# A change to a kernel

A Trainium2 kernel in raw Bass. Each change is traced through the code before it is run; then its result is given, and at the end why.

## The inputs

From the reference program:

~~~python
kernel_name = 'mk_adaln_d1_jaxref_r8_b8add2'
~~~

The reference program's inputs, by name, type and shape:

~~~text
L0_attn_x: float32 [8, 512, 128]
L0_attn_W_in: float32 [256, 128]
L0_attn_conv_w: float32 [128, 3]
L0_attn_W_x: float32 [96, 128]
L0_attn_W_dt: float32 [128, 64]
L0_attn_b_dt: float32 [128]
L0_attn_A_log: float32 [128, 16]
L0_attn_D_param: float32 [128]
L0_attn_W_C: float32 [128, 16]
L0_attn_W_out: float32 [128, 128]
L0_ffn_gate_w: float32 [2, 128]
L0_ffn_w1: float32 [2, 128, 512]
L0_ffn_b1: float32 [2, 512]
L0_ffn_w2: float32 [2, 512, 128]
L0_ffn_b2: float32 [2, 128]
L0_ffn_sw1: float32 [128, 512]
L0_ffn_sb1: float32 [512]
L0_ffn_sw2: float32 [512, 128]
L0_ffn_sb2: float32 [128]
L0_c: float32 [8, 128]
L0_wmod: float32 [128, 768]
~~~

## The kernel

This version passes the check below. Parts that the changes do not touch are left out, as marked.

~~~python
from contextlib import ExitStack
import numpy as np
import concourse.bass as bass
from concourse import mybir
FP32 = mybir.dt.float32
FP32R = mybir.dt.float32r
BF16 = mybir.dt.bfloat16
ALU = mybir.AluOpType
ACT = mybir.ActivationFunctionType
AX = mybir.AxisListType.X
BATCH, T, D = 8, 512, 128
STATES, RANK, HIDDEN, EXPERTS = 16, 64, 512, 2
NETS = EXPERTS + 1
CHUNKS = T // 128
HCH = HIDDEN // 128
TILES = NETS * HCH
PER_UNIT = 2
UNITS = STATES // PER_UNIT
ADDS = UNITS - 1
HALF = 32
LN_EPS, DT_EPS, GATE_FLOOR = 1e-5, 1e-5, 0.25
RING = 4
G_RING = 3
COLS = {}
# ... lines 25 to 29 left out
N_COLS = _at
SLOT_TILES = [[2], [3, 4], [5], [6, 7], [8], [9, 10], [11], [0, 1]]
MASK_AFTER = SLOT_TILES[0][-1]
assert MASK_AFTER < HCH - 1 and sorted(sum(SLOT_TILES, [])) == list(range(TILES))
MISC_ORDER = [("c", -1), ("o", -1), ("dt", 1), ("x2t", -1), ("b", 1), ("xn2t", -1), ("gate", -1)]
def adaln_kernel(nc, x, xT, cols, wsq, wmod, wlow, w1, w2, sel, ident, outT):
    ctx = ExitStack()
    with ctx:
        def sb(name, shape, dt=FP32):
            return ctx.enter_context(nc.sbuf_tensor(name, shape, dt))
        def sem(name):
            return ctx.enter_context(nc.semaphore(name))
        cols_sb = sb("cols_sb", [128, N_COLS])
        wsq_sb = sb("wsq_sb", [128, 4 * D])
        wmod_sb = sb("wmod_sb", [128, 6 * D])
        wlow_sb = sb("wlow_sb", [RANK, 4 * D])
        w1_sb = sb("w1_sb", [128, NETS, HIDDEN])
        w2_sb = sb("w2_sb", [128, NETS, HCH, D])
        sel_in = sb("sel_in", [128, STATES])
        ident_sb = sb("ident_sb", [128, 128])
        ident_bf = sb("ident_bf", [128, 128], BF16)
        sel_sb = sb("sel_sb", [128, STATES, 128], FP32R)
        m_dt = sb("m_dt", [128, D])
        m_c = sb("m_c", [128, D])
        a_pos = sb("a_pos", [128, STATES])
        a_neg = sb("a_neg", [128, STATES])
        b2_sum = sb("b2_sum", [128, 1])
        b2_gb = sb("b2_gb", [128, BATCH])
        c_silu = sb("c_silu", [128, BATCH])
        mod = sb("mod", [128, 6, BATCH])
        g_sign = sb("g_sign", [128, 2, BATCH])
        g_size = sb("g_size", [128, 2, BATCH])
        ones_col = sb("ones_col", [128, 1])
        half_neg = sb("half_neg", [128, BATCH * CHUNKS])
        eps_row = sb("eps_row", [128, CHUNKS])
        def col(name, i=0, n=1):
            return cols_sb[:, COLS[name][0] + i:COLS[name][0] + i + n]
        w_xc, w_z = wsq_sb[:, 0:D], wsq_sb[:, D:2 * D]
# ... lines 68 to 85 left out
        x2_norm, x2_tok = x_norm[:, 0], x_tok[:, 0]
# ... lines 87 to 90 left out
        dt_abs = sb("dt_abs", [128, T])
        dt_log = sb("dt_log", [128, T])
        dt_pos = sb("dt_pos", [128, T])
        x2_two = sb("x2_two", [128, 2, CHUNKS, 128])
        b_stats = sb("b_stats", [128, CHUNKS, 6])
        b_mv = sb("b_mv", [128, CHUNKS, 2])
        b_var = sb("b_var", [128, CHUNKS])
        b_rstd = sb("b_rstd", [128, CHUNKS])
        mean_two = sb("mean_two", [128, CHUNKS])
        neg_mean = sb("neg_mean", [128, CHUNKS])
        b_shift = sb("b_shift", [128, CHUNKS])
        h2 = sb("h2", [128, NETS, T])
        g_max = sb("g_max", [128, CHUNKS])
        g_sub = sb("g_sub", [128, CHUNKS, EXPERTS])
        g_exp = sb("g_exp", [128, CHUNKS, EXPERTS])
        g_den = sb("g_den", [128, CHUNKS])
        g_inv = sb("g_inv", [128, CHUNKS])
        g_prob = sb("g_prob", [128, CHUNKS, EXPERTS])
        g_first = sb("g_first", [128, CHUNKS], BF16)
        g_ring = sb("g_ring", [128, G_RING, T])
        net_sb = sb("net_sb", [128, T])
        out_sb = sb("out_sb", [128, T])
        bank = ctx.enter_context(nc.psum_tensor("bank", [128, 8, 512], FP32))
        misc = bank[:, 7, :]
        net_out = bank[:, 6, :]
        ld_cols, ld_wsq, ld_wmod, ld_wlow = sem("ld_cols"), sem("ld_wsq"), sem("ld_wmod"), sem("ld_wlow")
        ld_w1, ld_w2, ld_sel, ld_ident, ld_xT = sem("ld_w1"), sem("ld_w2"), sem("ld_sel"), sem("ld_ident"), sem("ld_xT")
        ld_x = [sem("ld_x_0"), sem("ld_x_1"), sem("ld_x_2_3"), sem("ld_x_4_5"), sem("ld_x_6_7")]
        consts_set, sel_done, ident_done, cond_done = sem("consts_set"), sem("sel_done"), sem("ident_done"), sem("cond_done")
        mod_mm, low_mm, mod_done, low_done = sem("mod_mm"), sem("low_mm"), sem("mod_done"), sem("low_done")
# ... lines 121 to 124 left out
        a_xt_done, a_h_done = sem("a_xt_done"), sem("a_h_done")
        xc_mm, z_mm, conv_mid, conv_done = sem("xc_mm"), sem("z_mm"), sem("conv_mid"), sem("conv_done")
        zs_done, xs_done = sem("zs_done"), sem("xs_done")
        b_mm, b_hi, b_lo, dt_mm = sem("b_mm"), sem("b_hi"), sem("b_lo"), sem("dt_mm")
        dt_act, dt_relu, dt_done, u_done = sem("dt_act"), sem("dt_relu"), sem("dt_done"), sem("u_done")
        b_cast, decay_done, bu_done, scan_done = sem("b_cast"), sem("decay_done"), sem("bu_done"), sem("scan_done")
        units_added, sum_done = sem("units_added"), sem("sum_done")
        c_mm, cs_done, y_done, o_mm, attn_done, x2_done = (sem("c_mm"), sem("cs_done"), sem("y_done"), sem("o_mm"),
                                                           sem("attn_done"), sem("x2_done"))
        x2t_mm, b_stats_done, b_mv_done = sem("x2t_mm"), sem("b_stats_done"), sem("b_mv_done")
        x2_tok_done = sem("x2_tok_done")
        b_var_done, b_rstd_done, b_norm_done = sem("b_var_done"), sem("b_rstd_done"), sem("b_norm_done")
        xn2t_mm, h2_done = sem("xn2t_mm"), sem("h2_done")
        gate_mm, gate_dve, gate_exp = sem("gate_mm"), sem("gate_dve"), sem("gate_exp")
        mask_mm, first_done, second_done = sem("mask_mm"), sem("first_done"), sem("second_done")
        net_scaled = sem("net_scaled")
        hid_mm, hid_done, net_mm = sem("hid_mm"), sem("hid_done"), sem("net_mm")
        out_done, stored = sem("out_done"), sem("stored")
        MISC_FREED = {"b": (b_lo, 1, 1), "gate": (gate_dve, 6, 2), "c": (cs_done, 1, 1), "o": (attn_done, 1, 1),
                      "dt": (dt_act, 3, 1), "x2t": (x2_tok_done, 1, 1),
                      "xn2t": (h2_done, 1, 1)}
        def seq(tile, b):
            return tile[:, bass.ds(b * T, T)]
        def settled(eng):
            eng.wait_ge(consts_set, 4)
        def hidden_bank(parity, t):
            return bank[:, 4 + (parity + t + (t > MASK_AFTER)) % 2]
        def mask_bank(parity):
            return bank[:, 4 + (parity + MASK_AFTER + 1) % 2]
        def units_released(i, k):
            k -= RING
            if k < 0:
                i, k = i - 1, k + UNITS
            return ADDS * i + max(k, 1)
        def stages(i):
            if not isinstance(i, int):
                return dict.fromkeys(("prepare", "scan", "mix", "experts"), True)
            return {n: 0 <= i + o < BATCH for n, o in
                    (("prepare", 1), ("scan", 0), ("mix", -1), ("experts", -2))}
        FIRST_LOOPED, END_LOOPED = 3, BATCH - 1
        GROUPS = [(0, 1), (1, 2), (2, 4), (4, 6), (6, 8)]
        assert GROUPS[-1][1] == BATCH
        def run_steps(eng, step):
            for i in range(FIRST_LOOPED):
                step(i, i % 2)
            with eng.Fori(0, (END_LOOPED - FIRST_LOOPED) // 2) as q:
                for half in range(2):
                    step(FIRST_LOOPED + half + 2 * q, (FIRST_LOOPED + half) % 2)
            for i in range(END_LOOPED, BATCH + 2):
                step(i, i % 2)
        block = ctx.enter_context(nc.Block())
        @block.sync
        def _(sp):
            x_v = x.rearrange("b (c p) d -> p b c d", p=128)
            for (first, end), loaded in zip(GROUPS, ld_x):
                sp.dma_start(x_tok[:, first:end], x_v[:, first:end]).then_inc(loaded, 16)
                if first == 0:
                    sp.dma_start(ident_sb[:], ident).then_inc(ld_ident, 16)
                    sp.dma_start(wsq_sb[:], wsq).then_inc(ld_wsq, 16)
            sp.dma_start(wlow_sb[:], wlow).then_inc(ld_wlow, 16)
            sp.dma_start(x_res[:], xT).then_inc(ld_xT, 16)
            sp.dma_start(w1_sb[:], w1).then_inc(ld_w1, 16)
            sp.dma_start(w2_sb[:], w2).then_inc(ld_w2, 16)
            with sp.Fori(0, BATCH) as b:
                sp.wait_ge(out_done, b + 1)
                sp.dma_start(outT[:, bass.ds(b * T, T)], out_sb[:]).then_inc(stored, 16)
            sp.wait_ge(stored, 16 * BATCH)
        @block.tensor
        def _(pe):
            pe.wait_ge(ld_wmod, 16)
            pe.wait_ge(cond_done, 1)
            for m in range(6):
                last = nc.tensor.matmul(bank[:, 2, m * BATCH:(m + 1) * BATCH], wmod_sb[:, m * D:(m + 1) * D], c_silu[:],
                                        start=True, stop=True)
            last.then_inc(mod_mm, 1)
            def transposes(b, par, normalised, count):
                pe.wait_ge(normalised, count)
                if not isinstance(b, int) or b >= 2:
                    pe.wait_ge(a_h_done, b - 1)
                for c in range(CHUNKS):
                    last = nc.tensor.transpose(bank[:, 4 + par, c * 128:(c + 1) * 128], x_norm[:, par, c], ident_sb[:])
                last.then_inc(a_xt_done, 1)
            def project(b, par):
                pe.wait_ge(a_h_done, b + 1)
                if not isinstance(b, int) or b >= 2:
                    pe.wait_ge(conv_done, 2 * b - 2)
                nc.tensor.matmul(bank[:, 6 + par], w_xc, h1[:, par], start=True, stop=True).then_inc(xc_mm, 1)
                if not isinstance(b, int) or b >= 2:
                    pe.wait_ge(zs_done, b - 1)
                nc.tensor.matmul(bank[:, par], w_z, h1[:, par], start=True, stop=True).then_inc(z_mm, 1)
            pe.wait_ge(ld_ident, 16)
            transposes(0, 0, a_norm_done, CHUNKS)
            pe.wait_ge(ld_wlow, 16)
            nc.tensor.matmul(bank[:, 3, 0:D], wlow_sb[:, 0:D], wlow_sb[:, D:2 * D], start=True, stop=True)
            nc.tensor.matmul(bank[:, 3, D:2 * D], wlow_sb[:, 2 * D:3 * D], wlow_sb[:, 3 * D:4 * D],
                             start=True, stop=True).then_inc(low_mm, 1)
            pe.wait_ge(ld_wsq, 16)
            transposes(1, 1, a_norm_done, 2 * CHUNKS)
            project(0, 0)
            def pair(q):
                b = 2 * q + 1
                transposes(b + 1, 0, a_norm_done, CHUNKS * (q + 3))
                project(b, 1)
                transposes(b + 2, 1, a_norm_pool, 2 * (q + 1))
                project(b + 1, 0)
            with pe.Fori(0, BATCH // 2 - 2) as q:
                pair(q)
            pe.wait_ge(mod_done, 1)
            pe.wait_ge(low_done, 2)
            pe.wait_ge(xs_done, 1)
            nc.tensor.matmul(bank[:, 2], w_b, seq(xs_all, 0), start=True, stop=True).then_inc(b_mm, 1)
            nc.tensor.matmul(bank[:, 3], m_dt[:], seq(xs_all, 0), start=True, stop=True).then_inc(dt_mm, 1)
            pair(BATCH // 2 - 2)
            project(BATCH - 1, 1)
            pe.wait_ge(zs_done, BATCH)
            pe.wait_ge(dt_relu, 1)
            pe.wait_ge(dt_act, 1)
            pe.wait_ge(sel_done, 1)
            pe.wait_ge(ident_done, 1)
            pe.wait_ge(ld_w1, 16)
            pe.wait_ge(ld_w2, 16)
            def misc_free(user, i):
                names = [n for n, _ in MISC_ORDER]
                at = names.index(user)
                if isinstance(i, int):
                    for n, (name, o) in enumerate(MISC_ORDER):
                        done = min(max(i + o + (n < at), 0), BATCH)
                        if done and name != user:
                            s, per, read = MISC_FREED[name]
                            pe.wait_ge(s, per * (done - 1) + read)
                else:
                    name, o = MISC_ORDER[at - 1]
                    s, per, read = MISC_FREED[name]
                    pe.wait_ge(s, per * (i + o - (at == 0)) + read)
            def step(i, par):
                on = stages(i)
                p, j, f = i + 1, i - 1, i - 2
                def hidden(b, parity, t):
                    if t == 0:
                        pe.wait_ge(h2_done, b + 1)
                    if t == min(HCH, MASK_AFTER + 2):
                        pe.wait_ge(first_done, b + 1)
                    if t == 2 * HCH:
                        pe.wait_ge(second_done, b + 1)
                    n = TILES * b + t - (t != MASK_AFTER + 1)
                    if not isinstance(b, int) or n > 0:
                        pe.wait_ge(hid_done, n)
                    e, m = divmod(t, HCH)
                    nc.tensor.matmul(hidden_bank(parity, t), w1_sb[:, e, m * 128:(m + 1) * 128], h2[:, e],
                                     start=True, stop=True).then_inc(hid_mm, 1)
                def output(b, t):
                    e, m = divmod(t, HCH)
                    if t == 0 and (not isinstance(b, int) or b > 0):
                        pe.wait_ge(net_scaled, b)
                    pe.wait_ge(hid_done, TILES * b + t + 1)
                    nc.tensor.matmul(net_out, w2_sb[:, e, m], g_ring[:, t % G_RING],
                                     start=(t == 0), stop=(t == TILES - 1)).then_inc(net_mm, 1)
                def experts_tiles(b, parity, k):
                    for t in SLOT_TILES[k]:
                        hidden(b, parity, t)
                        if t:
                            output(b, t - 1)
                    if t == TILES - 1:
                        output(b, t)
                for k in range(UNITS):
                    if on["scan"]:
# ... lines 291 to 295 left out
                        for s in range(PER_UNIT):
                            last = nc.tensor.matmul(bank[:, PER_UNIT * (k % 2) + s], sel_sb[:, PER_UNIT * k + s],
                                                    b_two[:, par], start=True, stop=True)
                        last.then_inc(b_cast, 1)
                    if k == 1 and on["mix"]:
                        misc_free("c", i)
                        nc.tensor.matmul(misc, m_c[:], seq(xs_all, j), start=True, stop=True).then_inc(c_mm, 1)
                    if k == 2 and on["mix"]:
                        misc_free("o", i)
                        pe.wait_ge(y_done, j + 1)
                        nc.tensor.matmul(misc, w_out, y_sb, start=True, stop=True).then_inc(o_mm, 1)
                    if k == 3 and on["prepare"]:
                        if isinstance(i, int) and i == 0:
                            pe.wait_ge(conv_done, 2 * BATCH)
                            pe.wait_ge(xs_done, BATCH)
                        misc_free("dt", i)
                        nc.tensor.matmul(misc, m_dt[:], seq(xs_all, p), start=True, stop=True).then_inc(dt_mm, 1)
                    if k == 4 and on["mix"]:
                        misc_free("x2t", i)
                        pe.wait_ge(x2_done, j + 1)
                        for c in range(CHUNKS):
                            last = nc.tensor.transpose(misc[:, c * 128:(c + 1) * 128], x2_two[:, 1 - par, c], ident_sb[:])
                        last.then_inc(x2t_mm, 1)
                    if k == 5 and on["prepare"]:
                        misc_free("b", i)
                        nc.tensor.matmul(misc, w_b, seq(xs_all, p), start=True, stop=True).then_inc(b_mm, 1)
                    if k == 7 and on["mix"]:
                        misc_free("gate", i)
                        for c in range(CHUNKS):
                            last = nc.tensor.matmul(misc[:, EXPERTS * c:EXPERTS * (c + 1)], h2[:, 0, c * 128:(c + 1) * 128],
                                                    col("gate", 0, EXPERTS), start=True, stop=True)
                        last.then_inc(gate_mm, 1)
                    if k < UNITS - 1 and on["experts"]:
                        experts_tiles(f, par, k)
                    if k == 6 and on["mix"]:
                        misc_free("xn2t", i)
                        pe.wait_ge(b_norm_done, CHUNKS * j + CHUNKS)
                        for c in range(CHUNKS):
                            last = nc.tensor.transpose(misc[:, c * 128:(c + 1) * 128], x2_norm[:, c], ident_sb[:])
                        last.then_inc(xn2t_mm, 1)
                    if k == 0 and on["experts"]:
                        pe.wait_ge(hid_done, TILES * f + MASK_AFTER)
                        pe.wait_ge(gate_dve, 6 * f + 6)
                        mask = mask_bank(par)
                        for c in range(CHUNKS):
                            last = nc.tensor.matmul(mask[:, c * 128:(c + 1) * 128],
                                                    g_first[:, c:c + 1].to_broadcast([128, 128]), ident_bf[:],
                                                    start=True, stop=True)
                        last.then_inc(mask_mm, 1)
                    if k == UNITS - 1 and on["mix"]:
                        experts_tiles(j, 1 - par, k)
            run_steps(pe, step)
        @block.scalar
        def _(act):
            act.dma_start(cols_sb[:], cols).then_inc(ld_cols, 16)
            act.dma_start(wmod_sb[:], wmod).then_inc(ld_wmod, 16)
            act.dma_start(sel_in[:], sel).then_inc(ld_sel, 16)
            act.wait_ge(ld_cols, 16)
            nc.scalar.activation(c_silu[:], col("c", 0, BATCH), ACT.Silu).then_inc(cond_done, 1)
            act.wait_ge(ld_sel, 16)
            nc.scalar.activation(sel_sb[:], sel_in[:].unsqueeze(2).to_broadcast([128, STATES, 128]), ACT.Copy).then_inc(sel_done, 1)
            def modulate(b, par):
                act.wait_ge(a_xt_done, b + 1)
                if not isinstance(b, int) or b >= 2:
                    act.wait_ge(z_mm, b - 1)
                settled(act)
                nc.scalar.activation(h1[:, par], bank[:, 4 + par], ACT.Identity, bias=mod[:, 0, bass.ds(b, 1)],
                                     scale=mod[:, 1, bass.ds(b, 1)]).then_inc(a_h_done, 1)
            def middle_tap_and_z(b, par):
                act.wait_ge(xc_mm, b + 1)
                if not isinstance(b, int) or b >= 2:
                    act.wait_ge(xs_done, b - 1)
                nc.scalar.activation(conv[:, par], bank[:, 6 + par], ACT.Copy, scale=col("conv", 1)).then_inc(conv_mid, 1)
                act.wait_ge(z_mm, b + 1)
                settled(act)
                nc.scalar.activation(seq(zs_all, b), bank[:, par], ACT.Silu).then_inc(zs_done, 1)
            def silu_conv(b, par):
                act.wait_ge(conv_done, 2 * b + 2)
                settled(act)
                nc.scalar.activation(seq(xs_all, b), conv[:, par], ACT.Silu).then_inc(xs_done, 1)
            def split_b(p, par, projected):
                act.wait_ge(b_mm, p + 1)
                nc.scalar.activation(b_two[:, par], projected, ACT.Copy).then_inc(b_hi, 1)
            def dt_parts(p, projected):
                act.wait_ge(dt_mm, p + 1)
                if not isinstance(p, int) or p > 0:
                    act.wait_ge(dt_done, p)
                nc.scalar.activation(dt_pos[:], projected, ACT.Relu, bias=col("b_dt")).then_inc(dt_relu, 1)
                nc.scalar.activation(dt_abs[:], projected, ACT.Abs, bias=col("b_dt")).then_inc(dt_act, 1)
            def dt_logarithm(p):
                act.wait_ge(dt_act, 3 * p + 1)
                nc.scalar.activation(dt_abs[:], dt_abs[:], ACT.Exp, scale=-1.0).then_inc(dt_act, 1)
                act.wait_ge(dt_act, 3 * p + 2)
                nc.scalar.activation(dt_log[:], dt_abs[:], ACT.Ln, bias=ones_col[:]).then_inc(dt_act, 1)
            def decays(i, k, par):
                if k == 0:
                    act.wait_ge(dt_done, i + 1)
                n = UNITS * i + k - RING + 1
                if not isinstance(i, int) or n > 0:
                    act.wait_ge(scan_done, n)
                for s in range(PER_UNIT):
                    n = PER_UNIT * k + s
                    last = nc.scalar.activation(a_ring[:, k % RING, s, 1:T], dt_two[:, par, 1:T], ACT.Exp,
                                                scale=a_neg[:, n:n + 1])
                last.then_inc(decay_done, 1)
            act.wait_ge(mod_done, 1)
            modulate(0, 0)
            modulate(1, 1)
            middle_tap_and_z(0, 0)
            def pair(q):
                b = 2 * q + 1
                modulate(b + 1, 0)
                middle_tap_and_z(b, 1)
                silu_conv(b - 1, 0)
                modulate(b + 2, 1)
                middle_tap_and_z(b + 1, 0)
                silu_conv(b, 1)
            with act.Fori(0, BATCH // 2 - 2) as q:
                pair(q)
            split_b(0, 0, bank[:, 2])
            pair(BATCH // 2 - 2)
            middle_tap_and_z(BATCH - 1, 1)
            silu_conv(BATCH - 2, 0)
            dt_parts(0, bank[:, 3])
            silu_conv(BATCH - 1, 1)
            nc.scalar.preload_act_table_set("natural_log_exp_and_others")
            dt_logarithm(0)
            nc.scalar.activation(a_pos[:], col("a_log", 0, STATES), ACT.Exp).then_inc(a_exp_done, 1)
            act.wait_ge(a_exp_done, 1)
            nc.scalar.activation(a_neg[:], a_pos[:], ACT.Copy, scale=-1.0).then_inc(a_done, 1)
            act.wait_ge(a_done, 1)
            act.wait_ge(consts_set, 4)
            decays(0, 0, 0)
            def step(i, par):
                on = stages(i)
                p, j, f = i + 1, i - 1, i - 2
                for k in range(UNITS):
                    if k == 7 and on["experts"]:
                        act.wait_ge(net_mm, TILES * f + TILES)
                        if not isinstance(f, int) or f > 0:
                            act.wait_ge(out_done, f)
                        settled(act)
                        nc.scalar.activation(net_sb[:], net_out, ACT.Identity, bias=b2_gb[:, bass.ds(f, 1)],
                                             scale=mod[:, 5, bass.ds(f, 1)]).then_inc(net_scaled, 1)
                    if k == 3 and on["prepare"]:
                        dt_parts(p, misc)
                    if k == 4 and on["mix"]:
                        act.wait_ge(x2t_mm, j + 1)
                        if not isinstance(j, int) or j > 0:
                            act.wait_ge(b_norm_done, CHUNKS * j)
                        nc.scalar.activation(x2_tok.rearrange("p c d -> p (c d)"), misc, ACT.Copy).then_inc(x2_tok_done, 1)
                    if k == 5 and on["prepare"]:
                        split_b(p, 1 - par, misc)
                    if k == 7 and on["mix"]:
                        act.wait_ge(gate_dve, 6 * j + 2)
                        nc.scalar.activation(g_exp[:], g_sub[:], ACT.Exp).then_inc(gate_exp, 1)
                    if on["experts" if k < UNITS - 1 else "mix"]:
                        b, parity = (f, par) if k < UNITS - 1 else (j, 1 - par)
                        for t in SLOT_TILES[k]:
                            act.wait_ge(hid_mm, TILES * b + t + 1)
                            n = TILES * b + t - G_RING + 1
                            if not isinstance(b, int) or n > 0:
                                act.wait_ge(net_mm, n)
                            nc.scalar.activation(g_ring[:, t % G_RING], hidden_bank(parity, t), ACT.Relu,
                                                 bias=col("b1", t)).then_inc(hid_done, 1)
                    if k == 5 and on["mix"]:
                        act.wait_ge(b_rstd_done, 2 * j + 2)
                        for c in range(CHUNKS):
                            nc.scalar.activation(x2_norm[:, c], x2_tok[:, c], ACT.Identity, bias=b_shift[:, c:c + 1],
                                                 scale=b_rstd[:, c:c + 1]).then_inc(b_norm_done, 1)
                    if k == 6 and on["mix"]:
                        act.wait_ge(xn2t_mm, j + 1)
                        if not isinstance(j, int) or j > 0:
                            act.wait_ge(second_done, j)
                            act.wait_ge(hid_mm, TILES * j - TILES + HCH)
                        settled(act)
                        nc.scalar.activation(h2[:, 0], misc, ACT.Identity, bias=mod[:, 3, bass.ds(j, 1)],
                                             scale=mod[:, 4, bass.ds(j, 1)]).then_inc(h2_done, 1)
                    if k == 4 and on["prepare"]:
                        dt_logarithm(p)
                    if k < UNITS - 1 and on["scan"]:
                        decays(i, k + 1, par)
                    if k == UNITS - 1 and on["prepare"]:
                        decays(p, 0, 1 - par)
            run_steps(act, step)
        @block.vector
        def _(dve):
            nc.vector.memset(ones_col[:], 1.0).then_inc(consts_set, 1)
            nc.vector.memset(half_neg[:], -0.5).then_inc(consts_set, 1)
            nc.vector.memset(a_ring[:, :, :, 0:1], 0.0).then_inc(consts_set, 1)
            nc.vector.memset(eps_row[:], LN_EPS).then_inc(consts_set, 1)
            def statistics(n):
                first, end = GROUPS[n]
                dve.wait_ge(ld_x[n], 16)
                for b in range(first, end):
                    for c in range(CHUNKS):
                        last = nc.vector.bn_stats(a_stats[:, CHUNKS * b + c], x_tok[:, b, c])
                last.then_inc(a_stats_done, 1)
                g = slice(CHUNKS * first, CHUNKS * end)
                even, odd = a_stats[:, g, 0:3], a_stats[:, g, 3:6]
# ... lines 496 to 506 left out
            def normalise(b, par):
                if not isinstance(b, int) or b >= 2:
                    dve.wait_ge(a_xt_done, b - 1)
                for c in range(CHUNKS):
                    stat = bass.ds(b * CHUNKS + c, 1)
                    nc.vector.tensor_scalar(x_norm[:, par, c], x_tok[:, bass.ds(b, 1), c], a_mean[:, stat],
                                            a_rstd[:, stat], ALU.subtract, ALU.mult).then_inc(a_norm_done, 1)
            def convolve(b, par):
                xc = bank[:, 6 + par]
                dve.wait_ge(conv_mid, b + 1)
                nc.vector.scalar_tensor_tensor(conv[:, par, 1:T], xc[:, 0:T - 1], col("conv", 0), conv[:, par, 1:T],
                                               ALU.mult, ALU.add).then_inc(conv_done, 1)
                dve.wait_ge(conv_done, 2 * b + 1)
                nc.vector.scalar_tensor_tensor(conv[:, par, 0:T - 1], xc[:, 1:T], col("conv", 2), conv[:, par, 0:T - 1],
                                               ALU.mult, ALU.add).then_inc(conv_done, 1)
            def b_low(p, par, projected):
                dve.wait_ge(b_hi, p + 1)
                low = b_two[HALF:2 * HALF, par]
                nc.vector.tensor_tensor(low, projected[HALF:2 * HALF], low, ALU.subtract).then_inc(b_lo, 1)
            def dt_sum(p, par):
                dve.wait_ge(dt_relu, p + 1)
                dve.wait_ge(dt_act, 3 * p + 3)
                nc.vector.scalar_tensor_tensor(dt_two[:, par], dt_log[:], DT_EPS, dt_pos[:],
                                               ALU.add, ALU.add).then_inc(dt_done, 1)
# ... lines 531 to 535 left out
            mps = bank[:, 2, 0:6 * BATCH].rearrange("p (m b) -> p m b", b=BATCH)
            nc.vector.tensor_copy(mod[:], mps).then_inc(mod_step, 1)
            nc.vector.tensor_tensor(b2_sum[:], col("b2", 0), col("b2", 1), ALU.add).then_inc(mod_step, 1)
            dve.wait_ge(mod_step, 2)
            gates, scales = mod[:, 2:6:3], mod[:, 1:5:3]
            nc.vector.tensor_scalar(scales, scales, 1.0, None, ALU.add).then_inc(mod_step, 1)
            nc.vector.tensor_scalar(g_sign[:], gates, 0.0, 2.0, ALU.is_ge, ALU.mult).then_inc(mod_step, 1)
            nc.vector.tensor_scalar(g_size[:], gates, -1.0, GATE_FLOOR, ALU.mult, ALU.max).then_inc(mod_step, 1)
            nc.vector.tensor_tensor(b2_sum[:], b2_sum[:], col("b2", 2), ALU.add).then_inc(mod_step, 1)
            dve.wait_ge(mod_step, 6)
            nc.vector.tensor_tensor(g_size[:], gates, g_size[:], ALU.max).then_inc(mod_step, 1)
            dve.wait_ge(mod_step, 7)
            nc.vector.scalar_tensor_tensor(gates, g_sign[:], -1.0, g_size[:], ALU.add, ALU.mult).then_inc(mod_step, 1)
            dve.wait_ge(mod_step, 8)
            nc.vector.tensor_scalar(b2_gb[:], mod[:, 5], b2_sum[:], None, ALU.mult).then_inc(mod_done, 1)
            dve.wait_ge(a_rstd_done, 2)
            normalise(1, 1)
# ... lines 553 to 556 left out
            dve.wait_ge(ld_ident, 16)
            nc.vector.tensor_copy(ident_bf[:], ident_sb[:]).then_inc(ident_done, 1)
            for b in range(0, BATCH, 2):
                group = b // 2 + 2
# ... lines 561 to 571 left out
            def step(i, par):
                on = stages(i)
                p, j, f = i + 1, i - 1, i - 2
                for k in range(UNITS):
# ... lines 576 to 582 left out
                    if k == 1 and on["mix"]:
                        dve.wait_ge(c_mm, j + 1)
                        dve.wait_ge(sum_done, j + 1)
                        nc.vector.tensor_tensor(y_sb, misc, s_sum[:], ALU.mult).then_inc(cs_done, 1)
                        dve.wait_ge(cs_done, j + 1)
                        nc.vector.scalar_tensor_tensor(y_sb, seq(xs_all, j), col("d"), y_sb,
# ... lines 589 to 595 left out
                    if k == 4 and on["mix"]:
                        dve.wait_ge(x2_tok_done, j + 1)
                        for c in range(CHUNKS):
                            nc.vector.bn_stats(b_stats[:, c], x2_tok[:, c]).then_inc(b_stats_done, 1)
                        dve.wait_ge(b_stats_done, CHUNKS * j + CHUNKS)
                        nc.vector.tensor_tensor(mean_two[:], b_stats[:, :, 1], b_stats[:, :, 4], ALU.add).then_inc(b_mv_done, 1)
# ... lines 602 to 605 left out
                    if k == 7 and on["mix"]:
                        scores = misc[:, 0:EXPERTS * CHUNKS].rearrange("p (c e) -> p c e", e=EXPERTS)
                        dve.wait_ge(gate_mm, j + 1)
                        nc.vector.tensor_reduce(g_max[:], scores, AX, ALU.max).then_inc(gate_dve, 1)
                        dve.wait_ge(gate_dve, 6 * j + 1)
                        nc.vector.tensor_tensor(g_sub[:], scores, g_max[:].unsqueeze(2).to_broadcast([128, CHUNKS, EXPERTS]),
                                                ALU.subtract).then_inc(gate_dve, 1)
                    if on["scan"]:
                        dve.wait_ge(bu_done, UNITS * i + k + 1)
# ... lines 615 to 638 left out
        def _(pool):
            pool.wait_ge(consts_set, 4)
            def rstd(n):
                first, end = GROUPS[n]
                g = slice(CHUNKS * first, CHUNKS * end)
                pool.wait_ge(a_sum_done, 3 * n + 3)
                nc.gpsimd.tensor_tensor(a_rstd[:, g], a_var[:, g], half_neg[:, g], ALU.pow).then_inc(a_rstd_done, 1)
            def normalise(n):
                b = 2 * n + 3
                tokens = bass.ds(CHUNKS * b, CHUNKS)
                pool.wait_ge(a_xt_done, 2 * n + 2)
                nc.gpsimd.tensor_tensor(x_norm[:, 1], x_tok[:].rearrange("p b c d -> p (b c) d")[:, tokens],
                                        a_mean[:, tokens].unsqueeze(2).to_broadcast([128, CHUNKS, D]),
                                        ALU.subtract).then_inc(a_norm_pool, 1)
                pool.wait_ge(a_norm_pool, 2 * n + 1)
                nc.gpsimd.tensor_tensor(x_norm[:, 1], x_norm[:, 1],
                                        a_rstd[:, tokens].unsqueeze(2).to_broadcast([128, CHUNKS, D]),
                                        ALU.mult).then_inc(a_norm_pool, 1)
            rstd(0)
            rstd(1)
            for group in range(2, len(GROUPS)):
                rstd(group)
                pool.wait_ge(a_rstd_done, group + 1)
                normalise(group - 2)
            def make_u(p, par):
                pool.wait_ge(dt_done, p + 1)
                nc.gpsimd.tensor_tensor(u_two[:, par], dt_two[:, par], seq(xs_all, p), ALU.mult).then_inc(u_done, 1)
            pool.wait_ge(ld_xT, 16)
            def step(i, par):
                on = stages(i)
                p, j, f = i + 1, i - 1, i - 2
                for k in range(UNITS):
                    if k == 4 and on["mix"]:
                        pool.wait_ge(b_mv_done, (CHUNKS + 1) * (j + 1))
                        if not isinstance(j, int) or j > 0:
                            pool.wait_ge(b_norm_done, CHUNKS * j)
                        nc.gpsimd.tensor_tensor(b_var[:], b_mv[:, :, 1], eps_row[:], ALU.add)
                        nc.gpsimd.tensor_tensor(neg_mean[:], mean_two[:], half_neg[:, 0:CHUNKS], ALU.mult).then_inc(b_var_done, 1)
                        pool.wait_ge(b_var_done, j + 1)
                        nc.gpsimd.tensor_tensor(b_rstd[:], b_var[:], half_neg[:, 0:CHUNKS], ALU.pow).then_inc(b_rstd_done, 1)
                        pool.wait_ge(b_rstd_done, 2 * j + 1)
                        nc.gpsimd.tensor_tensor(b_shift[:], neg_mean[:], b_rstd[:], ALU.mult).then_inc(b_rstd_done, 1)
                    if k == 2 and on["mix"]:
                        pool.wait_ge(attn_done, j + 1)
                        if not isinstance(j, int) or j > 1:
                            pool.wait_ge(out_done, j - 1)
                        nc.gpsimd.tensor_tensor(x2_two[:, 1 - par].rearrange("p c t -> p (c t)"), attn, seq(x_res, j),
                                                ALU.add).then_inc(x2_done, 1)
                    if on["scan"] and k:
                        pool.wait_ge(scan_done, UNITS * i + k + 1)
                        n = ADDS * i + k - 1
                        if not isinstance(i, int) or n > 0:
                            pool.wait_ge(units_added, n)
                        if k == 1 and (not isinstance(i, int) or i > 0):
                            pool.wait_ge(sum_done, i)
                        into = s_ring[:, 0] if k == 1 else s_acc[:]
                        nc.gpsimd.tensor_tensor(s_acc[:], into, s_ring[:, k % RING], ALU.add).then_inc(units_added, 1)
                    if k == 0 and on["experts"]:
                        pool.wait_ge(first_done, f + 1)
                        nc.gpsimd.tensor_tensor(h2[:, 2], h2[:, 0], h2[:, 1], ALU.subtract).then_inc(second_done, 1)
                    if k == 5 and on["prepare"]:
                        make_u(p, 1 - par)
                if on["scan"]:
                    pool.wait_ge(units_added, ADDS * i + ADDS)
                    if not isinstance(i, int) or i > 0:
                        pool.wait_ge(cs_done, i)
                    nc.gpsimd.tensor_tensor(s_sum[:], s_acc[:, 0], s_acc[:, 1], ALU.add).then_inc(sum_done, 1)
                if on["experts"]:
                    pool.wait_ge(net_scaled, f + 1)
                    if not isinstance(f, int) or f > 0:
                        pool.wait_ge(stored, 16 * f)
                    nc.gpsimd.tensor_tensor(out_sb[:], net_sb[:], x2_two[:, par].rearrange("p c t -> p (c t)"),
                                            ALU.add).then_inc(out_done, 1)
            run_steps(pool, step)
def kernel(**inputs):
# ... lines 714 to 716 left out
    def put(a):
        return np.ascontiguousarray(a)
# ... lines 719 to 749 left out
    aps = [nc.dram_tensor(k, v.shape, mybir.dt.from_np(v.dtype), kind="ExternalInput").ap() for k, v in arrays.items()]
    outT = nc.dram_tensor("outT", (D, BATCH * T), FP32, kind="ExternalOutput").ap()
# ... lines 752 to 755 left out
~~~

## The check

Each version is built for the chip and then run in the instruction-level simulator with its race detector on. The run must end, and the outputs must be finite and agree with the reference within bounds. A version can fail by a data race, a semaphore race, a deadlock, NaN or inf, wrong values, a read of memory that it has not written, or a refusal by the build. The simulator fills memory that was never written with NaN and refuses most reads of bytes that still belong to an earlier tile.

## Change 1, to the kernel above

~~~diff
--- before.py
+++ after.py
@@ -45,6 +45,8 @@
         wlow_sb = sb("wlow_sb", [RANK, 4 * D])
         w1_sb = sb("w1_sb", [128, NETS, HIDDEN])
         w2_sb = sb("w2_sb", [128, NETS, HCH, D])
+        w1_high = sb("w1_high", [128, HIDDEN], FP32R)
+        w1_low = sb("w1_low", [128, HIDDEN], FP32R)
         sel_in = sb("sel_in", [128, STATES])
         ident_sb = sb("ident_sb", [128, 128])
         ident_bf = sb("ident_bf", [128, 128], BF16)
@@ -100,6 +102,8 @@
         neg_mean = sb("neg_mean", [128, CHUNKS])
         b_shift = sb("b_shift", [128, CHUNKS])
         h2 = sb("h2", [128, NETS, T])
+        h2_high = sb("h2_high", [128, T], FP32R)
+        h2_low = sb("h2_low", [128, T], FP32R)
         g_max = sb("g_max", [128, CHUNKS])
         g_sub = sb("g_sub", [128, CHUNKS, EXPERTS])
         g_exp = sb("g_exp", [128, CHUNKS, EXPERTS])
@@ -137,12 +141,13 @@
         xn2t_mm, h2_done = sem("xn2t_mm"), sem("h2_done")
         gate_mm, gate_dve, gate_exp = sem("gate_mm"), sem("gate_dve"), sem("gate_exp")
         mask_mm, first_done, second_done = sem("mask_mm"), sem("first_done"), sem("second_done")
-        net_scaled = sem("net_scaled")
+        net_scaled, h2_low_done = sem("net_scaled"), sem("h2_low_done")
+        w1_high_done, w1_low_done = sem("w1_high_done"), sem("w1_low_done")
         hid_mm, hid_done, net_mm = sem("hid_mm"), sem("hid_done"), sem("net_mm")
         out_done, stored = sem("out_done"), sem("stored")
         MISC_FREED = {"b": (b_lo, 1, 1), "gate": (gate_dve, 6, 2), "c": (cs_done, 1, 1), "o": (attn_done, 1, 1),
                       "dt": (dt_act, 3, 1), "x2t": (x2_tok_done, 1, 1),
-                      "xn2t": (h2_done, 1, 1)}
+                      "xn2t": (h2_done, 2, 2)}
         def seq(tile, b):
             return tile[:, bass.ds(b * T, T)]
         def settled(eng):
@@ -241,6 +246,7 @@
             pe.wait_ge(dt_act, 1)
             pe.wait_ge(sel_done, 1)
             pe.wait_ge(ident_done, 1)
+            pe.wait_ge(w1_low_done, 1)
             pe.wait_ge(ld_w1, 16)
             pe.wait_ge(ld_w2, 16)
             def misc_free(user, i):
@@ -261,7 +267,7 @@
                 p, j, f = i + 1, i - 1, i - 2
                 def hidden(b, parity, t):
                     if t == 0:
-                        pe.wait_ge(h2_done, b + 1)
+                        pe.wait_ge(h2_low_done, b + 1)
                     if t == min(HCH, MASK_AFTER + 2):
                         pe.wait_ge(first_done, b + 1)
                     if t == 2 * HCH:
@@ -270,8 +276,14 @@
                     if not isinstance(b, int) or n > 0:
                         pe.wait_ge(hid_done, n)
                     e, m = divmod(t, HCH)
-                    nc.tensor.matmul(hidden_bank(parity, t), w1_sb[:, e, m * 128:(m + 1) * 128], h2[:, e],
-                                     start=True, stop=True).then_inc(hid_mm, 1)
+                    rows = slice(m * 128, (m + 1) * 128)
+                    out = hidden_bank(parity, t)
+                    if e == 0:
+                        nc.tensor.matmul(out, w1_high[:, rows], h2_high[:], start=True, stop=False)
+                        nc.tensor.matmul(out, w1_low[:, rows], h2_high[:], start=False, stop=False)
+                        nc.tensor.matmul(out, w1_high[:, rows], h2_low[:], start=False, stop=True).then_inc(hid_mm, 1)
+                    else:
+                        nc.tensor.matmul(out, w1_sb[:, e, rows], h2[:, e], start=True, stop=True).then_inc(hid_mm, 1)
                 def output(b, t):
                     e, m = divmod(t, HCH)
                     if t == 0 and (not isinstance(b, int) or b > 0):
@@ -319,12 +331,6 @@
                     if k == 5 and on["prepare"]:
                         misc_free("b", i)
                         nc.tensor.matmul(misc, w_b, seq(xs_all, p), start=True, stop=True).then_inc(b_mm, 1)
-                    if k == 7 and on["mix"]:
-                        misc_free("gate", i)
-                        for c in range(CHUNKS):
-                            last = nc.tensor.matmul(misc[:, EXPERTS * c:EXPERTS * (c + 1)], h2[:, 0, c * 128:(c + 1) * 128],
-                                                    col("gate", 0, EXPERTS), start=True, stop=True)
-                        last.then_inc(gate_mm, 1)
                     if k < UNITS - 1 and on["experts"]:
                         experts_tiles(f, par, k)
                     if k == 6 and on["mix"]:
@@ -344,6 +350,13 @@
                         last.then_inc(mask_mm, 1)
                     if k == UNITS - 1 and on["mix"]:
                         experts_tiles(j, 1 - par, k)
+                    if k == 7 and on["mix"]:
+                        misc_free("gate", i)
+                        pe.wait_ge(h2_done, 2 * j + 2)
+                        for c in range(CHUNKS):
+                            last = nc.tensor.matmul(misc[:, EXPERTS * c:EXPERTS * (c + 1)], h2[:, 0, c * 128:(c + 1) * 128],
+                                                    col("gate", 0, EXPERTS), start=True, stop=True)
+                        last.then_inc(gate_mm, 1)
             run_steps(pe, step)
         @block.scalar
         def _(act):
@@ -418,6 +431,8 @@
             silu_conv(BATCH - 2, 0)
             dt_parts(0, bank[:, 3])
             silu_conv(BATCH - 1, 1)
+            act.wait_ge(ld_w1, 16)
+            nc.scalar.activation(w1_high[:], w1_sb[:, 0], ACT.Copy).then_inc(w1_high_done, 1)
             nc.scalar.preload_act_table_set("natural_log_exp_and_others")
             dt_logarithm(0)
             nc.scalar.activation(a_pos[:], col("a_log", 0, STATES), ACT.Exp).then_inc(a_exp_done, 1)
@@ -466,11 +481,13 @@
                     if k == 6 and on["mix"]:
                         act.wait_ge(xn2t_mm, j + 1)
                         if not isinstance(j, int) or j > 0:
+                            act.wait_ge(h2_low_done, j)
                             act.wait_ge(second_done, j)
                             act.wait_ge(hid_mm, TILES * j - TILES + HCH)
                         settled(act)
-                        nc.scalar.activation(h2[:, 0], misc, ACT.Identity, bias=mod[:, 3, bass.ds(j, 1)],
-                                             scale=mod[:, 4, bass.ds(j, 1)]).then_inc(h2_done, 1)
+                        for h in (h2_high[:], h2[:, 0]):
+                            nc.scalar.activation(h, misc, ACT.Identity, bias=mod[:, 3, bass.ds(j, 1)],
+                                                 scale=mod[:, 4, bass.ds(j, 1)]).then_inc(h2_done, 1)
                     if k == 4 and on["prepare"]:
                         dt_logarithm(p)
                     if k < UNITS - 1 and on["scan"]:
@@ -664,6 +681,8 @@
                 pool.wait_ge(dt_done, p + 1)
                 nc.gpsimd.tensor_tensor(u_two[:, par], dt_two[:, par], seq(xs_all, p), ALU.mult).then_inc(u_done, 1)
             pool.wait_ge(ld_xT, 16)
+            pool.wait_ge(w1_high_done, 1)
+            nc.gpsimd.tensor_tensor(w1_low[:], w1_sb[:, 0], w1_high[:], ALU.subtract).then_inc(w1_low_done, 1)
             def step(i, par):
                 on = stages(i)
                 p, j, f = i + 1, i - 1, i - 2
@@ -684,6 +703,11 @@
                             pool.wait_ge(out_done, j - 1)
                         nc.gpsimd.tensor_tensor(x2_two[:, 1 - par].rearrange("p c t -> p (c t)"), attn, seq(x_res, j),
                                                 ALU.add).then_inc(x2_done, 1)
+                    if k == 6 and on["mix"]:
+                        pool.wait_ge(h2_done, 2 * j + 2)
+                        if not isinstance(j, int) or j > 0:
+                            pool.wait_ge(hid_mm, TILES * j - TILES + HCH)
+                        nc.gpsimd.tensor_tensor(h2_low[:], h2[:, 0], h2_high[:], ALU.subtract).then_inc(h2_low_done, 1)
                     if on["scan"] and k:
                         pool.wait_ge(scan_done, UNITS * i + k + 1)
                         n = ADDS * i + k - 1
~~~

### Trace

1. The diff, hunk by hunk:
   - New SBUF `w1_high`, `w1_low` [128,512] FP32R, then `h2_high`, `h2_low` [128,512] FP32R (2 KiB per partition each).
   - New semaphores `h2_low_done`, `w1_high_done`, `w1_low_done`. `MISC_FREED["xn2t"]` becomes `(h2_done, 2, 2)`.
   - PE prologue gains a wait on `w1_low_done`.
   - `hidden` waits on `h2_low_done` at t=0. For e=0 it issues three accumulating matmuls into one bank (4 or 5), and only the last increments `hid_mm`.
   - The gate matmuls at k=7 move from before `experts_tiles` to after `experts_tiles(j, 1 - par, k)`, with a wait on `h2_done`.
   - ScalarE copies `w1_sb[:, 0]` to `w1_high`, waits on `h2_low_done` at k=6, and writes `h2_high` and `h2[:, 0]` with one `h2_done` increment each.
   - GpSimd computes `w1_low` once, and `h2_low` at k=6 of each mix step.

2. Space. Four tensors add 8 KiB per partition. Several allocations are left out, so the total cannot be formed. The additions are small against about 208 KiB usable.

3. Weight split. Are `w1_high` and `w1_low` written before PE reads them? ScalarE waits `ld_w1` 16, copies, and increments `w1_high_done`. GpSimd waits `w1_high_done` 1, subtracts `w1_high` from `w1_sb[:, 0]`, and increments `w1_low_done`. PE waits `w1_low_done` 1 before any step. The GpSimd wait follows the ScalarE copy, so one wait covers both tensors. All GpSimd operands are SBUF, as they must be.

4. `h2_done` counts. Each mix item j now adds 2, so item 0 ends at 2 and item 7 at 16. `misc_free("gate", i)` in the loop takes the previous user xn2t, o=-1: 2*(i-1)+2 = 2j+2. For i=3, j=2, that is 6, which is both writes of item 2. With integer i=1, done for xn2t is min(max(1-1+1,0),8)=1, giving 2*0+2=2. Printed waits on `h2_done` all use the doubled count; the left-out VectorE lines are not judged.

5. `h2_high`, `h2_low` and `h2[:, 0]` overwrites. Can item j overwrite data that item j-1 still needs? ScalarE at k=6 waits `h2_low_done` j (the subtraction of j-1 has read both), `second_done` j, and `hid_mm` 12j-12+4, which is tiles 0 to 3 of item j-1. GpSimd repeats the `hid_mm` wait before `h2_low`. For j=1 that value is 4, and tile 3 of item 0 is issued at k=1 of step 2, before k=6. The gate reads of `h2[:, 0]` for j-1 are behind `gate_dve` 6(j-1)+2, which ScalarE passed at k=7 of the previous step. These reuses are ordered.

6. Accumulation. The three matmuls use start True/False/False and stop False/False/True in one bank, back to back on PE. The bank is shared with no other open group: the hidden and mask banks alternate and `hidden` waits `hid_done` n for the bank's earlier reader. The Trainium skill's PSUM page says the first matmul of a group clears the written bits and later ones add, which this follows.

7. GpSimd at k=6. It waits `h2_done` 2j+2, which ScalarE raises at its own k=6 after `xn2t_mm`. PE issues that transpose at k=6 after `b_norm_done`, from ScalarE's k=5. The wait for `h2_low` precedes GpSimd's add of unit 6; nothing in PE's xn2t path printed needs that add. No cycle appears here.

8. The moved gate block. Does anything issued ahead of it on PE need what the gate produces? At k=7 of a mix step, PE now runs `experts_tiles(j, 1 - par, 7)` with `SLOT_TILES[7] = [0, 1]`. First mix step: i=1, j=0.
   - t=0: `hidden(0, ., 0)` waits `h2_low_done` 1; n = 0+0-1+... with MASK_AFTER=2, `t != 3` is true, so n=-1, no wait. `hid_mm` becomes 1. No output, because t=0.
   - t=1: `hidden(0, ., 1)`: n = 0, no wait. `hid_mm` becomes 2. Then `output(b, t - 1)`, that is `output(0, 0)`, executes `pe.wait_ge(hid_done, TILES * b + t + 1)` = 1.
   - Only after that does PE reach `misc_free("gate", i)` and the matmuls with `last.then_inc(gate_mm, 1)`.

9. Who raises `hid_done` to 1? ScalarE's Relu in the block `if on["experts" if k < UNITS - 1 else "mix"]`, at k=7 for t=0. Ahead of it in the same step of ScalarE's stream stands, unchanged:
   `act.wait_ge(gate_dve, 6 * j + 2)` followed by the `g_exp` activation. For j=0 it needs `gate_dve` 2.

10. Who raises `gate_dve` to 2? VectorE at k=7: `dve.wait_ge(gate_mm, j + 1)`, then the `tensor_reduce` (1) and the `g_sub` subtraction (2). It needs `gate_mm` 1. The only printed increment of `gate_mm` is the moved block. Some VectorE lines are left out, but the printed 6-per-item numbering starts with these two increments, and they sit behind the `gate_mm` wait.

11. The loop closes: PE sits in `output(0, 0)` on `hid_done` 1; ScalarE sits before its Relu on `gate_dve` 2; VectorE sits on `gate_mm` 1; PE issues the gate matmuls later in its own stream. A wait blocks its engine's stream, so none of the three can move. Could `hid_done` already be 1? Tile 0 of item 0 is the first Relu; no experts step ran at i=0 or 1, so it is 0. In the earlier order, the gate matmuls preceded the expert tiles, so ScalarE's wait could be met even while PE waited for `hid_done`.

12. Remaining: gate after tiles does not change bank 7 users. FP32R operands pair with FP32R in all three new matmuls, as `sel_sb` is already declared, and `h2[:, 0]` and `w1_sb` keep FP32 elsewhere.

13. Weighing. The cycle in steps 8 to 11 holds on every schedule, at step i=1, before any output is stored. No data race or unwritten read was found before it, and the build limits looked met. The forecast is a hang.

Verdict before the run: it deadlocks (chance of passing: 3 in 100).

### Result

The version deadlocked.

~~~text
DeadlockException: Deadlock detected!
simulate(): machine quiescent with 14 timeline(s) still parked — deadlock:
  Core 0: ACT waits for DVE, DVE waits for PE, PE waits for ACT.
  The program has branches, so an instruction said to be still to come may never run.
  Core 0: ACT is stuck at I-1424 (Activation, kernel.py:466): gate_dve (Sem168) is 0 and must be >= 2. DVE I-2373 (TensorReduce, kernel.py:626) would add 1, but DVE is stuck at it; 35 more instructions would add to it.
  Core 0: DVE is stuck at I-2373 (TensorReduce, kernel.py:626): gate_mm (Sem167) is 0 and must be >= 1. PE I-309 (Matmult, kernel.py:357) would add 1, but comes 7 instructions after I-298, where PE is stuck; 5 more instructions would add to it.
  Core 0: PE is stuck at I-298 (Matmult, kernel.py:292): hid_done (Sem178) is 0 and must be >= 1. ACT I-1426 (Activation, kernel.py:474) would ad
~~~

## Trying a fix

Step 11 found this loop: I-1424 is ScalarE's `gate_dve` wait, I-2373 VectorE's `gate_mm` wait, and I-298 PE's `hid_done` wait. The message is cut inside its PE line. PE must issue the gate matmuls before `experts_tiles(j, 1 - par, k)`; the `h2_done` wait can stay.

~~~diff
--- before.py
+++ after.py
@@ -349,6 +349,4 @@
                                                     start=True, stop=True)
                         last.then_inc(mask_mm, 1)
-                    if k == UNITS - 1 and on["mix"]:
-                        experts_tiles(j, 1 - par, k)
                     if k == 7 and on["mix"]:
                         misc_free("gate", i)
@@ -358,4 +356,5 @@
                                                     col("gate", 0, EXPERTS), start=True, stop=True)
                         last.then_inc(gate_mm, 1)
+                        experts_tiles(j, 1 - par, k)
             run_steps(pe, step)
         @block.scalar
~~~

The gate matmuls need only `h2_done` 2j+2, raised by ScalarE at k=6, so VectorE can raise `gate_dve` and ScalarE can reach its Relu. The high and low split stays whole. The hang may have hidden a count in a left-out VectorE line, an FP32R value error or a race around `h2_low`; the printed counts of `h2_low_done` and `hid_mm` agree, so these weigh little. Chance of passing: 88 in 100.

The patched version passed the check.

The run confirms that the order on PE closed the ring; the patched version was not run on a chip. This cures the fault and gives up only the later place of the gate matmuls. "must issue" is too strong: ScalarE's `g_exp` block could instead go behind its k=7 Relus, untried. "need only `h2_done`" is false in integer steps: there `misc_free` loops over `MISC_ORDER` and waits for the other users too.

## Why change 1 failed

The deciding rule comes from the code and the message: a semaphore wait blocks what follows on that engine's stream, so a producer cannot stand behind a wait that needs its own result.

Before the change, PE's place for the gate matmuls, ahead of the k=7 tiles, matched ScalarE's, where the gate wait also stands ahead of the Relus.

A chip would be harmed too (not run): the Trainium skill's page on hangs lists an unsatisfiable set of semaphore waits as a cause.

The trace in hindsight. The forecast was right. Step 8 decided it, by running `output(0, 0)` ahead of the moved matmuls, and steps 9 to 11 closed the ring.

Step 10 noted that some VectorE lines are left out; the message settles that `TensorReduce` is where DVE is parked and would add the first `gate_dve` increment. The patched version keeps the new tensors, the three-matmul split and the `h2_done` wait, so the points of steps 2, 3, 5 and 6 about space, order and accumulation raise no objection in the simulator. That settles nothing for the chip.

To carry over. When a block that raises a semaphore is moved later on its engine, list every wait it now stands behind and follow each wait's producer through the other engines' streams, starting with the first trip. Here a wait hidden inside a called helper (`output`) closed the ring.
